# A change to a kernel

A Trainium2 kernel in raw Bass. Each change is traced through the code before it is run; then its result is given, and at the end why.

## The inputs

From the reference program:

~~~python
kernel_name = 'mk_perceiver_d1_seqx_r4_df94c9'
~~~

The reference program's inputs, by name, type and shape:

~~~text
x: float32 [1, 128, 256]
ctx_1024: float32 [1, 12544, 256]
L0_xattn_ln_l_w: float32 [256]
L0_xattn_ln_l_b: float32 [256]
L0_xattn_ln_c_w: float32 [256]
L0_xattn_ln_c_b: float32 [256]
L0_xattn_Wq: float32 [256, 1024]
L0_xattn_Wkv: float32 [256, 2048]
L0_xattn_Wo: float32 [1024, 256]
L0_xattn_bo: float32 [256]
L0_attn_Wq: float32 [256, 256]
L0_attn_bq: float32 [256]
L0_attn_Aq: float32 [8, 256]
L0_attn_Bq: float32 [256, 8]
L0_attn_Wk: float32 [256, 256]
L0_attn_bk: float32 [256]
L0_attn_Ak: float32 [8, 256]
L0_attn_Bk: float32 [256, 8]
L0_attn_Wv: float32 [256, 256]
L0_attn_bv: float32 [256]
L0_attn_Av: float32 [8, 256]
L0_attn_Bv: float32 [256, 8]
L0_attn_Wo: float32 [256, 256]
L0_attn_bo: float32 [256]
L0_attn_Ao: float32 [8, 256]
L0_attn_Bo: float32 [256, 8]
L0_ffn_weight: float8_e4m3fn [256, 256]
L0_ffn_weight_scale: float32 []
L0_ffn_bias: float32 [256]
~~~

## The kernel

This version passes the check below. Parts that the changes do not touch are left out, as marked.

~~~python
from contextlib import ExitStack
import numpy as np
import concourse.bass as bass
from concourse import mybir
ALU = mybir.AluOpType
ACT = mybir.ActivationFunctionType
AX_X = mybir.AxisListType.X
F32 = mybir.dt.float32
F32R = mybir.dt.float32r
BF16 = mybir.dt.bfloat16
U8 = mybir.dt.uint8
U16 = mybir.dt.uint16
I32 = mybir.dt.int32
FP16 = mybir.dt.float16
P = 128
EPS = 1e-5
FP8_MAX = 448.0
# ... lines 18 to 22 left out
):
    _, N, D = x.shape
    PAIRS = ctx.shape[0]
    H, DH = Wo.shape[1], Wo.shape[0]
    INNER = H * DH
    KD = D // P
    TILES = 2 * PAIRS
    S = TILES * P
    MI = INNER // P
    PASSES = 2
    HP = H // PASSES
    CH = 2
    HC = HP // CH
    CW = HC * P
    IH = INNER // PASSES
    ALL = PASSES * TILES
    SCALE = DH ** -0.5
    MH = MI // PASSES
    CM = MH // CH
    SLOTS = 4
    EXP_LO, EXP_HI = (float(np.float32(np.exp(np.float64(s)))) for s in (-11.0, 11.0))
    AH = 16
    AD = D // AH
    R = aAq.shape[0]
    HT = P // AD
    assert N == P and D == 2 * P and ctx.shape[1:] == (P, 2, D)
    with ExitStack() as stack:
        def sb(name, shape, dt=F32):
            return stack.enter_context(nc.sbuf_tensor(name, shape, dt))
        def sem(name):
            return stack.enter_context(nc.semaphore(name))
        wide = [stack.enter_context(nc.psum_tensor(f"wide{n}", [P, 2, 512], F32)) for n in range(4)]
        bank = [wide[n // 2][:, n % 2, :] for n in range(8)]
        acc = [bank[m][:, :].rearrange("p (a n q) -> p a n q", a=2, n=2) for m in range(MH)]
# ... lines 57 to 63 stand in the diff
        foldT = sb("foldT", [P, KD, D])
        lat = sb("lat", [P, D])
# ... lines 66 to 77 left out
        diff = [sb(f"diff{s}", [P, KD, 2 * P]) for s in range(2)]
        d_hi, d_lo = ([sb(f"{n}{s}", [P, KD, 2 * P], F32R) for s in range(2)] for n in ("d_hi", "d_lo"))
        ex = [sb(f"ex{b}", [P, HP, P]) for b in range(2)]
        ph = [sb(f"ph{b}", [P, HP, 2, P], F32R) for b in range(2)]
        vhl = [sb(f"vhl{b}", [P, HP, 2, DH], F32R) for b in range(2)]
# ... lines 83 to 93 stand in the diff
        f_sum = sb("f_sum", [P, D])
        identb = sb("identb", [P, P], BF16)
        ones_row = sb("ones_row", [1, P])
        neg_half, half_pow = sb("neg_half", [P, 2]), sb("half_pow", [P, 2])
        warm = sb("warm", [P, 1])
        head_mask = sb("head_mask", [P, HT])
        col_all = sb("col_all", [P, 6 * KD])
        lat_w, lat_b, ctx_w, ctx_b, abq_col, abk_col = (col_all[:, n * KD:(n + 1) * KD] for n in range(6))
        neg_w = sb("neg_w", [P, KD])
        stats = sb("stats", [P, 6])
        mv = sb("mv", [P, 2])
        veps = sb("veps", [P, 1])
        rstd = sb("rstd", [P, 1])
        c_stats = [sb(f"c_stats{b}", [P, 6]) for b in range(2)]
        c_mv = [sb(f"c_mv{s}", [P, 2, 2]) for s in range(2)]
        c_rstd = [sb(f"c_rstd{s}", [P, 2]) for s in range(SLOTS)]
        c_veps = [sb(f"c_veps{s}", [P, 2]) for s in range(2)]
# ... lines 111 to 139 stand in the diff
        s_x = sem("x_loaded")
        s_cols = sem("cols_loaded")
        s_wq = [sem(f"wq_half{n}_loaded") for n in range(PASSES)]
        s_wk = [sem(f"wk_half{n}_loaded") for n in range(PASSES)]
        s_wv = [sem(f"wv_half{n}_loaded") for n in range(PASSES)]
        s_wo = sem("wo_loaded")
        s_late = sem("late_weights_loaded")
        s_const = sem("pool_constants_ready")
        s_dstep = sem("dve_step_done")
        s_pstep = sem("pool_step_done")
        s_var = sem("variance_ready")
        s_rstd = sem("rstd_ready")
# ... lines 152 to 164 left out
        s_wvlo = sem("folded_wv_lo_ready")
# ... lines 166 to 180 left out
        s_vlo = sem("values_lo_ready")
        s_scores = sem("scores_ready")
        s_exp = sem("exp_ready")
        s_clip = sem("probs_clipped")
        s_phi = sem("probs_hi_ready")
        s_plo = sem("probs_lo_ready")
        s_den = sem("denominators_added")
# ... lines 188 to 213 stand in the diff
        s_apT2 = sem("self_probsT_bank_2_ready")
        s_apv = sem("self_outputs_computed")
        s_ao = sem("self_outputs_normalised")
# ... lines 217 to 225 stand in the diff
        s_ffn = sem("fp8_linear_computed")
        s_y = sem("y_ready")
        s_out = sem("out_stored")
        LATE = 16 * (1 + 4 * 3 + 2 + 3)
        def row(v):
            return v.rearrange("(a d) -> a d", a=1)
        def rows(w):
            return w.rearrange("(k p) n -> p k n", p=P)
        x_rows = x.rearrange("a n d -> (a n) d")
# ... lines 235 to 241 stand in the diff
            for p in range(PASSES):
                pair(p, 0, 0)
                with eng.Fori(1, 1 + LOOPED, UNROLL) as i:
                    for u in range(UNROLL):
                        pair(p, i + u, 1 + u)
                for i in range(1 + LOOPED, PAIRS):
                    pair(p, i, i)
        def half_1(t, k, a):
            return t[:, k, CH * CW:2 * CH * CW].rearrange("p (c a q) -> p c a q", c=CH, a=2)[:, :, a, :]
# ... lines 251 to 257 stand in the diff
            if isinstance(i, int) and i + ahead >= PAIRS:
# ... lines 259 to 264 left out
        def _(sp):
# ... lines 266 to 294 left out
            def late(dst, src):
# ... lines 296 to 304 stand in the diff
            def pair(p, i, phase):
                gp = p * PAIRS + i
                static = isinstance(i, int)
                ended = static and p == PASSES - 1
                if not (ended and i + 4 >= PAIRS):
                    over = static and i + 4 >= PAIRS
# ... lines 311 to 336 left out
        def _(pool):
# ... lines 338 to 371 left out
            def pair(p, i, phase):
# ... lines 373 to 378 left out
                if not (static and p == 0 and i == 0):
                    pool.wait_ge(s_exp, 2 * CH * gp)
                    pool.wait_ge(s_vlo, 2 * gp)
                if p == 0 and not over:
                    ctx_rstd(gp + 3, s3, s3_4, i + 3)
                else:
# ... lines 385 to 394 stand in the diff
            def mm3(dst, hi, lo, mhi, mlo, start, stop):
                pe.matmul(dst, hi, mhi, start=start, stop=False)
                pe.matmul(dst, hi, mlo, start=False, stop=False)
                return pe.matmul(dst, lo, mhi, start=False, stop=stop)
            def values(p, gp, s, b, first=False):
                g = 2 * gp + b
                if b == 0:
                    pe.wait_ge(s_dlo, gp + 1)
# ... lines 403 to 409 left out
            def scores(p, gp, s, b, c, first=False):
                g = 2 * gp + b
                if not first:
                    pe.wait_ge(s_exp, CH * (g - 1) + c + 1)
                cols = slice((p * CH + c) * CW, (p * CH + c + 1) * CW)
                keys = slice(b * P, (b + 1) * P)
                for k in range(KD):
# ... lines 417 to 434 stand in the diff
                        ins = pe.matmul(dst[:, n * D:(n + 1) * D], wkv[:, 0, half, k, m * P:(m + 1) * P], foldT[:, k, :],
# ... lines 436 to 497 left out
            def pair(p, i, phase):
                gp = p * PAIRS + i
                static = isinstance(i, int)
                for b in range(2):
                    next_p = p + 1 if static and i == PAIRS - 1 and b == 1 else p
                    first = static and i == 0 and b == 0
                    last = static and i == PAIRS - 1 and b == 1
                    ended = last and p == PASSES - 1
                    if next_p > p and not ended:
                        pe.wait_ge(s_wvlo, KD * PASSES)
                        pe.wait_ge(s_qklo, 2 * KD * CH)
                    if not ended:
# ... lines 510 to 516 stand in the diff
                            pe.wait_ge(s_wk[1], 16)
                        else:
                            pe.wait_ge(s_wkE, CH + extra)
# ... lines 520 to 528 left out
                    if p == 0 and extra in VALUE_STEPS:
                        n = extra - VALUE_STEPS[0]
                        if n:
                            pe.wait_ge(s_wvlo, KD + n)
                        else:
# ... lines 534 to 607 stand in the diff
                    ins = pe.transpose(bank[n][:, j * P:(j + 1) * P], a_p[:, 4 * n + j, :], ident[:, :])
                ins.then_inc(s_apTp, 1)
# ... lines 610 to 647 stand in the diff
                ins = pe.transpose(fq_bank[:, k * P:(k + 1) * P], f_q[:, k * P:(k + 1) * P], identb[:, :])
            ins.then_inc(s_fqTp, 1)
            pe.wait_ge(s_fqT, 1)
            pe.wait_ge(s_fwT, 1)
# ... lines 652 to 655 left out
        def _(act):
# ... lines 657 to 684 left out
            def exps(g, s4, b, c, used=True):
                act.wait_ge(s_scores, CH * g + c + 1)
                if used and c == 0:
                    act.wait_ge(s_den, g - 1)
                act.activation(ex[b][:, c * HC:(c + 1) * HC, :], sc_bank[c][:, :].rearrange("p (h q) -> p h q", h=HC),
                               ACT.Exp, scale=c_rstd[s4][:, b:b + 1]).then_inc(s_exp, 1)
            def p_high(g, b, used=True):
                act.wait_ge(s_clip, g + 1)
# ... lines 693 to 701 stand in the diff
            for k in range(KD):
                act.activation(latT[:, k, :], LAT_BANK[:, k * P:(k + 1) * P], ACT.Identity, bias=lat_b[:, k:k + 1],
                               scale=lat_w[:, k:k + 1]).then_inc(s_latT, 1)
# ... lines 705 to 723 left out
            def pair(p, i, phase):
                gp = p * PAIRS + i
                static = isinstance(i, int)
                ended = static and p == PASSES - 1
                begun = static and p == 0 and i == 0
                for b in range(2):
                    g = 2 * gp + b
                    more1 = not (ended and i == PAIRS - 1 and b == 1)
# ... lines 732 to 738 stand in the diff
                        v_high(g + 1, s4, 1 - b, used=not (begun and b == 0))
                        for c in range(CH):
                            exps(g + 1, s4, 1 - b, c, used=not (begun and b == 0))
                    if b == 0 and not (ended and i + 2 >= PAIRS):
                        s2 = slot(p, phase, 2, 2)
                        act.wait_ge(s_row[s2], (gp + (2 - s2)) * 16 + 32 * s2)
                        act.wait_ge(s_scores, 2 * CH * (gp + 1))
                        act.copy(d_hi[s2][:, :, :], diff[s2][:, :, :]).then_inc(s_dhi, 1)
# ... lines 747 to 760 left out
            def effective_weights(n):
                act.wait_ge(s_awp[n], 1)
# ... lines 763 to 795 stand in the diff
            act.dma_start(out_rows, y[:, :]).then_inc(s_out, 16)
        @block.vector
        def _(dve):
            count = [0]
            def link(ins):
                count[0] += 1
                ins.then_inc(s_dstep, 1)
                dve.wait_ge(s_dstep, count[0])
            nvar = [0]
            def normalise(dst, src):
                nvar[0] += 1
                link(dve.bn_stats(stats[:, :], src[:, :]))
                link(dve.bn_aggr(mv[:, :], stats[:, :]))
                dve.tensor_scalar(veps[:, :], mv[:, 1:2], EPS, None, ALU.add).then_inc(s_var, 1)
                dve.wait_ge(s_rstd, nvar[0])
                return dve.tensor_scalar(dst[:, :], src[:, :], mv[:, 0:1], rstd[:, 0:1], ALU.subtract, ALU.mult)
# ... lines 812 to 823 left out
            def v_low(g, s4, b):
                dve.wait_ge(s_vhi, g + 1)
                dve.scalar_tensor_tensor(vhl[b][:, :, 1, :], v_bank[:, :].rearrange("p (h d) -> p h d", h=HP),
                                         c_rstd[s4][:, b:b + 1], vhl[b][:, :, 0, :].bitcast(F32), ALU.mult, ALU.subtract)\
                   .then_inc(s_vlo, 1)
            def difference(s4, s):
                dve.tensor_tensor(diff[s][:, :, :], t_pair[s4][:, 0:KD, :],
                                  t_pair[s4][:, KD, :].unsqueeze(1).to_broadcast([P, KD, 2 * P]), ALU.subtract)\
                   .then_inc(s_diff, 1)
# ... lines 833 to 838 stand in the diff
                   .then_inc(s_plo, 1)
            def add_den(p, g, b, first):
                dve.wait_ge(s_clip, g + 1)
                if first:
                    dve.tensor_copy(den[p], ex[b][:, :, :]).then_inc(s_den, 1)
                else:
                    dve.wait_ge(s_den, g)
                    dve.tensor_tensor(den[p], den[p], ex[b][:, :, :], ALU.add).then_inc(s_den, 1)
# ... lines 847 to 903 left out
            def pair(p, i, phase):
# ... lines 905 to 910 left out
                for b in range(2):
# ... lines 912 to 916 left out
                    if b == 0 and not (ended and i + 3 >= PAIRS):
                        dve.wait_ge(s_tin[s3_4], landed(p, i, phase, 3, SLOTS))
                        dve.wait_ge(s_dlo, gp + 2)
                        difference(s3_4, s3)
                    if b == 1 and not (ended and i + 2 >= PAIRS):
# ... lines 922 to 939 stand in the diff
                        ctx_aggr(s3, 1)
                        ctx_veps(gp + 3, s3)
                    extra = step_of(p, i, b)
                    if p == 0 and extra in QK_STEPS:
                        n = extra - QK_STEPS[0]
                        dve.wait_ge(s_qkhi, KD * CH + n + 1)
                        dve.tensor_tensor(half_1(qk_lo, n // 2, n % 2), side_bank[:, :].rearrange("p (c q) -> p c q", c=CH),
                                          half_1(qk_hi, n // 2, n % 2).bitcast(F32), ALU.subtract).then_inc(s_qklo, 1)
# ... lines 948 to 1022 stand in the diff
            dve.tensor_tensor(f_q[:, :], f_sum[:, :], f_magic[:, :], ALU.subtract).then_inc(s_fq, 1)
# ... lines 1024 to 1028 left out
PRE = "L0_xattn_"
_OUTS = [((1, 128, 256), 'float32')]
def kernel(**inputs):
# ... lines 1032 to 1034 left out
    given = {name: np.asarray(v) for name, v in inputs.items()}
    D = given["x"].shape[-1]
    ctx = given["ctx_1024"]
    S = ctx.shape[1]
    INNER = given[PRE + "Wq"].shape[1]
    DH = 64
# ... lines 1041 to 1044 left out
    first = np.broadcast_to(ctx.reshape(S // (2 * P), 1, 1, 2 * P, D)[..., 0], (S // (2 * P), P, 1, 2 * P))
    vectors = [given[n] for n in (PRE + "ln_l_w", PRE + "ln_l_b", PRE + "ln_c_w", PRE + "ln_c_b",
                                  "L0_attn_bq", "L0_attn_bk")]
    laid = dict(
        x=given["x"], ctx=pairs, ctxT=np.concatenate([keys_T, first], axis=2),
        cols=np.concatenate([v.reshape(D // P, P).T for v in vectors], axis=1),
        Wq=halves(given[PRE + "Wq"]), Wk=halves(given[PRE + "Wkv"][:, 0:INNER]),
# ... lines 1052 to 1063 stand in the diff
        arrays[f"in_{name}_dram"] = a
        args[name] = nc.dram_tensor(f"in_{name}_dram", a.shape, mybir.dt.from_np(a.dtype), kind="ExternalInput").ap()
# ... lines 1066 to 1071 left out
~~~

## The check

Each version is built for the chip and then run in the instruction-level simulator with its race detector on. The run must end, and the outputs must be finite and agree with the reference within bounds. A version can fail by a data race, a semaphore race, a deadlock, NaN or inf, wrong values, a read of memory that it has not written, or a refusal by the build. The simulator fills memory that was never written with NaN and refuses most reads of bytes that still belong to an earlier tile. The race detector takes semaphore waits and drains, with what follows from them, as order. Queue order serves between TensorE's matmuls and transposes, except in the row-tile case below; on another engine it does not order a compute instruction's write after an earlier compute instruction's read, whatever the distance. It also counts as data races, when nothing orders them, two engines on one PSUM bank and 32-partition quadrant, reads included; two matmuls from different row tiles of one tiling mode into one bank and quadrant; and two Pool instructions in which different Q7 cores both read or both write the same 16 partitions, the cores being counted from each operand's start partition. A wait on an engine's compute instruction covers its earlier compute instructions. Most reads of SBUF or PSUM bytes last written under another tensor's name are refused, padding included.

## Change 1, to the kernel above

~~~diff
--- before.py
+++ after.py
@@ -57,7 +57,7 @@
         sc_bank, v_bank, side_bank = bank[4:6], bank[6], bank[7]
         KEY_BANK, Q_BANK, LAT_BANK = (bank[0], bank[1]), (bank[7], bank[5]), bank[4]
         QK_WIDE = ((wide[1], wide[0]), (wide[3], wide[1]))
-        DEN_BANK = (bank[4], bank[5])
+        WO_BANK = (bank[4], bank[5], v_bank, side_bank)
         align_pad = sb("align_pad", [P, 32])
         ident = sb("ident", [P, P])
         x_sb = sb("x_sb", [P, D])
@@ -83,11 +83,12 @@
         den_all = sb("den_all", [P, PASSES, HP, P])
         den = [den_all[:, p, :, :] for p in range(PASSES)]
         osum = [[sb(f"osum{p}{c}", [P, 2, CM, P]) for c in range(CH)] for p in range(PASSES)]
-        rden = [sb(f"rden{c}", [P, CW]) for c in range(CH)]
-        a_k1 = sb("a_k1", [P, P])
+        rden = [sb(f"rden{p}", [P, HP]) for p in range(PASSES)]
+        x1 = sb("x1", [P, D])
+        bo_all = sb("bo_all", [P, D])
+        par_mask = sb("par_mask", [P, 2])
         ones_sq = sb("ones_sq", [P, P])
         f_bytes = sb("f_bytes", [P, KD, D], U8)
-        f_w = sb("f_w", [P, KD, D], BF16)
         f_wT = sb("f_wT", [P, KD, D], BF16)
         aw = [sb(f"aw{n}", [P, KD, D]) for n in "qkvo"]
         f_b = sb("f_b", [P, D])
@@ -111,29 +112,30 @@
         rstd_all, sig_all = (sb(n, [P, TILES]) for n in ("rstd_all", "sig_all"))
         av = sb("av", [P, AH, AD + 1])
         a_max = sb("a_max", [P, AH])
+        a_bias = sb("a_bias", [P, AH])
         a_recip = sb("a_recip", [P, AH])
         amax = sb("amax", [P, 1])
+        f_top = sb("f_top", [P, 1])
         f_xs = sb("f_xs", [P, 1])
         f_inv = sb("f_inv", [P, 1])
         f_row_scale = sb("f_row_scale", [P, 1])
         f_ws = sb("f_ws", [P, 1])
         f_q = sb("f_q", [P, D], BF16)
         f_qT = sb("f_qT", [P, KD, P], BF16)
-        bo_row = sb("bo_row", [1, D])
         aa_all = sb("aa_all", [R, 4 * D])
         aa = [aa_all[:, n * D:(n + 1) * D] for n in range(4)]
         abT = [sb(f"abT{n}", [R, D]) for n in "qkvo"]
         abv_row, abo_row = sb("abv_row", [1, D]), sb("abo_row", [1, D])
         wo2 = wkv[:, :, :, :, :].rearrange("p a n k m -> p (a n k m)").rearrange("p (h d) -> p h d", h=H)
-        akT = den_all[:, :, :, :].rearrange("p n h q -> p (n h q)").rearrange("p (k h t) -> p k h t", k=KD, h=HT)
+        akT = den[0][:, 0:2 * KD, :].rearrange("p (k a) t -> p k a t", k=KD)
         a_p = wq[:, :, :, :].rearrange("p n k m -> p (n k m)").rearrange("p (h t) -> p h t", h=AH)
         t_flat = t_all[:, :, :, :].rearrange("p s k q -> p (s k q)")
         a_pT = t_flat[:, 0:AH * P].rearrange("p (h t) -> p h t", h=AH)
         t_rest = t_flat[:, AH * P:AH * P + 2 * KD * D].bitcast(U16).rearrange("p (n k d) -> p n k d", n=4, k=KD)
         f_u, f_mag, f_sgn, f_h = (t_rest[:, n, :, :] for n in range(4))
         awE = x_pair
-        x1, hn, x2, x2b = (ex[0][:, 2 * n:2 * n + 2, :].rearrange("p h q -> p (h q)") for n in range(4))
-        fn, fv, f_pow, f_magic = diff[0][:, 0, :], diff[0][:, 1, :], diff[1][:, 0, :], diff[1][:, 1, :]
+        hn, f_c, x2, x2b = (ex[0][:, 2 * n:2 * n + 2, :].rearrange("p h q -> p (h q)") for n in range(4))
+        fv, f_pow, f_magic = diff[0][:, 1, :], diff[1][:, 0, :], diff[1][:, 1, :]
         y = lat
         hT, aqT, aoT = latT, qT[:, 0:KD, :], qT[:, KD:2 * KD, :]
         ao = wkE[:, 0, :].rearrange("p (h d) -> p h d", h=AH)
@@ -188,26 +190,27 @@
         s_pv = sem("pv_done")
         s_part = sem("output_parts_copied")
         s_save = sem("outputs_saved")
-        s_denp = sem("denominators_on_all_partitions")
+        s_acc = sem("last_output_sums_done")
+        s_denp = sem("denominators_by_query")
         s_rden = sem("denominators_inverted")
-        s_osn = sem("outputs_normalised")
+        s_wop = sem("heads_projected")
+        s_x1 = sem("heads_added_to_x")
         s_lora = sem("loraA_scaled")
         s_awp = [sem(f"attn_weights_{n}_computed") for n in "qkvo"]
         s_awE = [sem(f"attn_weights_{n}_ready") for n in "qkvo"]
-        s_xattn = sem("cross_attention_computed")
         s_hn = sem("h_normalised")
         s_hTp = sem("h_transposed")
         s_hT = sem("hT_ready")
         s_akp = sem("self_k_computed")
         s_aqp = sem("self_q_computed")
-        s_ak1 = sem("self_kT_heads_8_15_with_bias")
         s_avp = sem("self_v_computed")
         s_aqT = sem("self_qT_ready")
-        s_akT = [sem(f"self_kT_half{m}_ready") for m in range(KD)]
+        s_akT = sem("self_kT_halves_ready")
         s_av = sem("self_v_ready")
         s_ascore = sem("self_scores_computed")
         s_amax = sem("self_max_ready")
         s_ashift = sem("self_scores_shifted")
+        s_abias = sem("self_max_negated_and_scaled")
         s_aexp = sem("self_exp_ready")
         s_apTp = sem("self_probs_transposed")
         s_apT = sem("self_probsT_banks_0_1_3_ready")
@@ -217,9 +220,7 @@
         s_aoTp = sem("self_outputs_transposed")
         s_aoT = sem("self_outputsT_ready")
         s_attn = sem("self_attention_computed")
-        s_fw = sem("fp8_weights_decoded")
-        s_fwTp = sem("fp8_weights_transposed")
-        s_fwT = sem("fp8_weightsT_ready")
+        s_fwT = sem("fp8_weights_decoded")
         s_fq = sem("fp8_rows_rounded")
         s_fqTp = sem("fp8_rows_transposed")
         s_fqT = sem("fp8_rowsT_ready")
@@ -235,7 +236,8 @@
         out_rows = out.rearrange("a n d -> (a n) d")
         CHUNK_M = [range(c * CM, (c + 1) * CM) for c in range(CH)]
         block = stack.enter_context(nc.Block())
-        AW_BANK = (0, 6, 3, 3)
+        AW_BANK = (3, 0, 3, 2)
+        PLAIN = (0, 2)
         UNROLL = 4
         LOOPED = 40
         def passes(eng, pair):
@@ -251,7 +253,9 @@
         def step_of(p, i, b):
             return 2 * (i - LOOPED - 1) + b if isinstance(i, int) and i > LOOPED else -1
         KEY_STEPS, QK_STEPS, VALUE_STEPS = range(0, 2), range(2, 6), range(6, 8)
-        DEN_STEPS, WO_STEPS = range(0, 2), range(4, 8)
+        DEN_STEP, WO_STEPS, LORA_STEP = 0, range(1, 1 + HP), 1 + HP
+        def place(m, a):
+            return m // CM * HC + a * CM + m % CM
         def slot(p, phase, ahead, n):
             return (p * PAIRS + phase + ahead) % n
         def stored(p, i, ahead):
@@ -296,9 +300,9 @@
                 sp.dma_start(dst, src, allow_slow_non_contiguous=True).then_inc(s_late, 16)
             scale_all = bass.AP(f_scale.tensor, 0, [[0, P], [1, 1]])
             bias_all = bass.AP(f_bias.tensor, 0, [[0, P], [1, D]])
-            late_loads = [(bo_row[:, :], row(bo))]
+            late_loads = [(bo_all[:, :], bass.AP(bo.tensor, 0, [[0, P], [1, D]]))]
             for n, (w, a, b_) in enumerate(((aWq, aAq, aBq), (aWk, aAk, aBk), (aWv, aAv, aBv), (aWo, aAo, aBo))):
-                late_loads += [(aw[n][:, :, :], rows(w)), (aa[n], a), (abT[n][:, :], b_.rearrange("d r -> r d"))]
+                late_loads += [(aw[n][:, :, :], rows(w)), (aa[n], a), (abT[n][:, :], b_)]
             late_loads += [(abv_row[:, :], row(abv)), (abo_row[:, :], row(abo)),
                            (f_bytes[:, :, :], rows(f_weight.bitcast(U8))), (f_ws[:, :], scale_all), (f_b[:, :], bias_all)]
             assert 16 * len(late_loads) == LATE
@@ -385,10 +389,6 @@
                     ctx_again(s3_4, i + 3 - PAIRS if over else i + 3)
             passes(pool, pair)
             inv_sqrt(2)
-            pool.wait_ge(s_ak1, 1)
-            pool.wait_ge(s_const, 5)
-            pool.tensor_tensor(akT[:, 1, :, :], a_k1[:, :].unsqueeze(1).to_broadcast([P, HT, P]),
-                               head_mask[:, :].unsqueeze(2).to_broadcast([P, HT, P]), ALU.mult).then_inc(s_akT[1], 1)
             inv_sqrt(3)
         @block.tensor
         def _(pe):
@@ -417,18 +417,32 @@
                     ins = mm3(sc_bank[c][:, :], d_hi[s][:, k, keys], d_lo[s][:, k, keys], qk_hi[:, k, cols],
                               qk_lo[:, k, cols], k == 0, k == KD - 1)
                 ins.then_inc(s_scores, 1)
-            def weighted_sum(gp, b, start, stop, saved=0):
+            def weighted_sum(gp, b, start, stop, saved=0, ended=False):
                 g = 2 * gp + b
-                pe.wait_ge(s_plo, g + 1)
+                if not ended:
+                    pe.wait_ge(s_plo, g + 1)
                 pe.wait_ge(s_vlo, g + 1)
                 for m in range(MH):
+                    if ended and m % CM == 0:
+                        pe.wait_ge(s_plo, g + 1 + m // CM)
                     if saved:
                         pe.wait_ge(s_save, saved - MH + m + 1)
                     for a in range(2):
-                        at = m // CM * HC + a * CM + m % CM
                         ins = pe.matmul(acc[m][:, a, :, :], vhl[b][:, 2 * m + a, :, :].rearrange("p n d -> p (n d)"),
-                                        ph[b][:, at, :, :], start=start and a == 0, stop=stop and a == 1)
-                ins.then_inc(s_pv, 1)
+                                        ph[b][:, place(m, a), :, :], start=start and a == 0, stop=stop and a == 1)
+                    if ended:
+                        ins.then_inc(s_acc, 1)
+                if not ended:
+                    ins.then_inc(s_pv, 1)
+            def denominators(dst, by_head, start, stop):
+                for h in range(HP):
+                    ins = pe.matmul(dst[:, h:h + 1], by_head[:, h, :], ones_sq[:, 0:1], start=start and h == 0,
+                                    stop=stop and h == HP - 1)
+                if stop:
+                    ins.then_inc(s_denp, 1)
+            def project(p, m, a, dst):
+                pe.matmul(dst, osum[p][m // CM][:, a, m % CM, :], wo2[:, p * HP + 2 * m + a, :], start=True, stop=True)\
+                  .then_inc(s_wop, 1)
             def key_fold(half, ms, dst):
                 for n, m in enumerate(ms):
                     for k in range(KD):
@@ -510,7 +524,13 @@
                         values(next_p, gp + b, slot(p, phase, b, 2), 1 - b)
                         for c in range(CH):
                             scores(next_p, gp + b, slot(p, phase, b, 2), 1 - b, c)
-                    weighted_sum(gp, b, first, last, saved=p * MH if first else 0)
+                    if ended:
+                        pe.wait_ge(s_vlo, ALL)
+                        pe.wait_ge(s_den, ALL - 1)
+                        denominators(v_bank, den[1], True, False)
+                        pe.wait_ge(s_clip, ALL + 1)
+                        denominators(v_bank, ex[b], False, True)
+                    weighted_sum(gp, b, first, last, saved=p * MH if first else 0, ended=ended)
                     extra = step_of(p, i, b)
                     if p == 0 and extra in KEY_STEPS:
                         if extra == 0:
@@ -534,74 +554,73 @@
                             pe.wait_ge(s_wv[1], 16)
                             pe.wait_ge(s_qklo, 2 * KD * CH)
                         value_fold(1, n, side_bank)
-                    if p == 1 and extra in DEN_STEPS:
-                        denominators_0(extra)
+                    if p == 1 and extra == DEN_STEP:
+                        pe.wait_ge(s_const, 4)
+                        pe.wait_ge(s_wvlo, KD * PASSES)
+                        denominators(side_bank, den[0], True, True)
                     if p == 1 and extra in WO_STEPS:
-                        n = extra - WO_STEPS[0]
-                        if n == 0:
-                            pe.wait_ge(s_late, LATE)
+                        h = extra - WO_STEPS[0]
+                        if h == 0:
                             pe.wait_ge(s_wo, 32)
-                            pe.wait_ge(s_osn, CH)
-                            pe.matmul(side_bank[:, 0:D], ones_row[:, :], bo_row[:, :], start=True, stop=False)
-                        project(0, n // 2, range((n % 2) * 2, (n % 2) * 2 + 2))
-            def denominators_0(c):
-                if c == 0:
-                    pe.wait_ge(s_const, 4)
-                    pe.wait_ge(s_wvlo, KD * PASSES)
-                else:
-                    pe.wait_ge(s_rden, c)
-                pe.wait_ge(s_den, TILES)
-                pe.matmul(side_bank[:, :], ones_sq[:, :], den[0][:, c * HC:(c + 1) * HC, :], start=True, stop=True)\
-                  .then_inc(s_denp, 1)
-            def project(p, c, ats):
-                for at in ats:
-                    a, m = at // CM, c * CM + at % CM
-                    ins = pe.matmul(side_bank[:, 0:D], osum[p][c][:, a, m % CM, :], wo2[:, p * HP + 2 * m + a, :],
-                                    start=False, stop=(p == 1 and (c, at) == (CH - 1, HC - 1)))
+                            pe.wait_ge(s_save, MH)
+                            pe.wait_ge(s_rden, 1)
+                        else:
+                            pe.wait_ge(s_x1, h + 1)
+                        project(0, h // 2, h % 2, side_bank[:, h % 2 * D:(h % 2 + 1) * D])
+            passes(pe, pair)
+            def weights_plain(n):
+                pe.matmul(bank[AW_BANK[n]][:, :], ident[:, :], aw[n][:, :, :].rearrange("p k d -> p (k d)"),
+                          start=True, stop=False)
+            def weights_lora(n):
+                for k in range(KD):
+                    ins = pe.matmul(bank[AW_BANK[n]][:, k * D:(k + 1) * D], aa[n][:, k * P:(k + 1) * P], abT[n][:, :],
+                                    start=False, stop=(k == KD - 1))
+                ins.then_inc(s_awp[n], 1)
+            def busy(dst, n):
+                for _ in range(n):
+                    pe.matmul(dst[:, 0:P], ident[:, :], ident[:, :], start=True, stop=True)
+            def projected(n, m, dst):
+                for k in range(KD):
+                    ins = pe.matmul(dst, awE[n][:, k, m * P:(m + 1) * P], hT[:, k, :], start=(k == 0), stop=(k == KD - 1))
                 return ins
-            passes(pe, pair)
-            def effective_weights(n):
-                for k in range(KD):
-                    for m in range(KD):
-                        dst = bank[AW_BANK[n]][:, k * D + m * P:k * D + (m + 1) * P]
-                        pe.matmul(dst, aw[n][:, m, k * P:(k + 1) * P], ident[:, :], start=True, stop=False,
-                                  is_transpose=True)
-                        ins = pe.matmul(dst, aa[n][:, k * P:(k + 1) * P], abT[n][:, m * P:(m + 1) * P],
-                                        start=False, stop=True)
-                ins.then_inc(s_awp[n], 1)
-            pe.wait_ge(s_exp, CH * ALL)
-            pe.wait_ge(s_den, ALL)
-            for c in range(CH):
-                pe.matmul(DEN_BANK[c][:, :], ones_sq[:, :], den[1][:, c * HC:(c + 1) * HC, :], start=True, stop=True)\
-                  .then_inc(s_denp, 1)
+            for m in range(MH):
+                pe.wait_ge(s_save, PASSES * MH - MH + m + 1)
+                if m == 0:
+                    pe.wait_ge(s_rden, 2)
+                for a in range(2):
+                    project(1, m, a, WO_BANK[m][:, a * D:(a + 1) * D])
+            pe.wait_ge(s_late, LATE)
             pe.wait_ge(s_lora, 1)
-            effective_weights(1)
-            for c in range(CH):
-                pe.wait_ge(s_osn, CH + c + 1)
-                ins = project(1, c, range(HC))
-            ins.then_inc(s_xattn, 1)
-            effective_weights(0)
+            weights_plain(0)
+            weights_lora(0)
+            weights_plain(1)
             pe.wait_ge(s_hn, 1)
             for k in range(KD):
                 ins = pe.transpose(bank[1][:, k * P:(k + 1) * P], hn[:, k * P:(k + 1) * P], ident[:, :])
             ins.then_inc(s_hTp, 1)
+            weights_lora(1)
             pe.wait_ge(s_hT, 1)
-            for n, banks, done in ((1, (3, 1), s_akp), (0, (2, 2), s_aqp)):
-                pe.wait_ge(s_awE[n], 1)
-                for m in range(KD):
-                    for k in range(KD):
-                        ins = pe.matmul(bank[banks[m]][:, m * P:(m + 1) * P], awE[n][:, k, m * P:(m + 1) * P],
-                                        hT[:, k, :], start=(k == 0), stop=(k == KD - 1))
-                ins.then_inc(done, 1)
+            pe.wait_ge(s_awE[0], 1)
+            for m in range(KD):
+                ins = projected(0, m, bank[1][:, (2 + m) * P:(3 + m) * P])
+            ins.then_inc(s_aqp, 1)
+            pe.wait_ge(s_awE[1], 1)
+            for m in range(KD):
+                ins = projected(1, m, bank[2][:, m * P:(m + 1) * P])
+            ins.then_inc(s_akp, 1)
+            weights_plain(2)
             pe.wait_ge(s_aqT, 1)
-            for n in range(4):
-                m, half = n // 2, n % 2
-                if half == 0:
-                    pe.wait_ge(s_akT[m], 1)
-                pe.matmul(bank[4 + n][:, :], aqT[:, m, :],
-                          akT[:, m, 4 * half:4 * half + 4, :].rearrange("p h t -> p (h t)"),
-                          start=True, stop=True).then_inc(s_ascore, 1)
-            effective_weights(2)
+            for m in range(KD):
+                pe.wait_ge(s_akT, m + 1)
+                for r in range(4):
+                    rows_r = slice(32 * r, 32 * r + 32)
+                    ins = pe.matmul(bank[4 + r][:, 2 * m * P:2 * (m + 1) * P], aqT[rows_r, m, :],
+                                    akT[rows_r, m, :, :].rearrange("p a t -> p (a t)"), start=True, stop=True)
+                    if m == KD - 1:
+                        ins.then_inc(s_ascore, 1)
+            weights_lora(2)
+            weights_plain(3)
+            weights_lora(3)
             def transposed_probs(n):
                 pe.wait_ge(s_aexp, n + 1)
                 for j in range(4):
@@ -610,38 +629,34 @@
             transposed_probs(0)
             transposed_probs(1)
             pe.wait_ge(s_awE[2], 1)
-            pe.wait_ge(s_ashift, 2)
+            pe.wait_ge(s_aexp, 1)
             for k in range(KD):
-                pe.matmul(bank[5][:, 0:D], hT[:, k, :], awE[2][:, k, :], start=(k == 0), stop=False)
-            pe.matmul(bank[5][:, 0:D], ones_row[:, :], abv_row[:, :], start=False, stop=True).then_inc(s_avp, 1)
+                pe.matmul(bank[4][:, 0:D], hT[:, k, :], awE[2][:, k, :], start=(k == 0), stop=False)
+            pe.matmul(bank[4][:, 0:D], ones_row[:, :], abv_row[:, :], start=False, stop=True).then_inc(s_avp, 1)
+            pe.wait_ge(s_awE[3], 1)
             transposed_probs(2)
             transposed_probs(3)
             pe.wait_ge(s_av, 1)
-            for h in range(AH):
-                if h % 4 == 0:
-                    pe.wait_ge(*((s_apT, 1), (s_apT, 2), (s_apT2, 1), (s_apT, 3))[h // 4])
-                ins = pe.matmul(bank[4][:, h * (AD + 1):(h + 1) * (AD + 1)], a_pT[:, h, :], av[:, h, :],
+            for at in range(AH):
+                h = 8 * (at // 2 % 2) + 2 * (at // 4) + at % 2
+                if at % 4 == 0:
+                    pe.wait_ge(*((s_apT, 1), (s_apT, 2), (s_apT2, 1), (s_apT, 3))[at // 4])
+                ins = pe.matmul(bank[5][:, h * (AD + 1):(h + 1) * (AD + 1)], a_pT[:, at, :], av[:, h, :],
                                 start=True, stop=True)
             ins.then_inc(s_apv, 1)
-            effective_weights(3)
+            pe.matmul(bank[6][:, 0:D], ones_row[:, :], abo_row[:, :], start=True, stop=False)
+            busy(bank[7], 2)
             pe.wait_ge(s_ao, 1)
             for k in range(KD):
-                ins = pe.transpose(bank[5][:, k * P:(k + 1) * P],
+                ins = pe.transpose(bank[4][:, k * P:(k + 1) * P],
                                    ao[:, :, :].rearrange("p h d -> p (h d)")[:, k * P:(k + 1) * P], ident[:, :])
             ins.then_inc(s_aoTp, 1)
-            pe.matmul(bank[6][:, 0:D], ones_row[:, :], abo_row[:, :], start=True, stop=False)
+            busy(bank[7], 2)
             pe.wait_ge(s_aoT, 1)
-            pe.wait_ge(s_awE[3], 1)
             for k in range(KD):
                 ins = pe.matmul(bank[6][:, 0:D], aoT[:, k, :], awE[3][:, k, :], start=False, stop=(k == KD - 1))
             ins.then_inc(s_attn, 1)
-            pe.wait_ge(s_fw, 1)
-            fw_bank = bank[7][:, :].bitcast(BF16)
-            for m in range(KD):
-                for k in range(KD):
-                    ins = pe.transpose(fw_bank[:, k * D + m * P:k * D + (m + 1) * P], f_w[:, m, k * P:(k + 1) * P],
-                                       identb[:, :])
-            ins.then_inc(s_fwTp, 1)
+            busy(bank[7], 16)
             pe.wait_ge(s_fq, 1)
             fq_bank = bank[0][:, :].bitcast(BF16)
             for k in range(KD):
@@ -693,9 +708,18 @@
                 if used:
                     act.wait_ge(s_pv, g - 1)
                 act.copy(ph[b][:, :, 0, :], ex[b][:, :, :]).then_inc(s_phi, 1)
+            def p_high_last(g, b):
+                act.wait_ge(s_pv, g - 1)
+                for c in range(CH):
+                    act.wait_ge(s_clip, g + 1 + c)
+                    heads = slice(c * HC, (c + 1) * HC)
+                    act.copy(ph[b][:, heads, 0, :], ex[b][:, heads, :]).then_inc(s_phi, 1)
             def save_part(p):
-                act.wait_ge(s_pv, TILES * (p + 1))
+                if p == 0:
+                    act.wait_ge(s_pv, TILES)
                 for m in range(MH):
+                    if p > 0:
+                        act.wait_ge(s_acc, m + 1)
                     act.copy(osum[p][m // CM][:, :, m % CM, :], acc[m][:, :, 0, :]).then_inc(s_part, 1)
             act.wait_ge(s_cols, 16)
             act.wait_ge(s_latTp, 1)
@@ -732,7 +756,10 @@
                     s4 = slot(p, phase, b, SLOTS)
                     if static and p > 0 and i == 0 and b == 0:
                         save_part(p - 1)
-                    p_high(g, b, used=not begun)
+                    if more1:
+                        p_high(g, b, used=not begun)
+                    else:
+                        p_high_last(g, b)
                     if b == 1 and more1:
                         act.wait_ge(s_crstd, stored(p, i, 1))
                     if more1:
@@ -763,33 +790,35 @@
                 act.copy(awE[n][:, :, :], bank[AW_BANK[n]][:, :].rearrange("p (k d) -> p k d", k=KD))\
                    .then_inc(s_awE[n], 1)
             def self_exp(n):
-                act.wait_ge(s_ashift, n + 1)
-                act.activation(a_p[:, 4 * n:4 * n + 4, :], a_p[:, 4 * n:4 * n + 4, :], ACT.Exp,
-                               scale=AD ** -0.5).then_inc(s_aexp, 1)
+                heads = slice(4 * n, 4 * n + 4)
+                if n in PLAIN:
+                    act.wait_ge(s_abias, PLAIN.index(n) + 1)
+                    for j in range(4):
+                        at = 4 * n + j
+                        ins = act.activation(a_p[:, at, :], bank[4 + n][:, j * P:(j + 1) * P], ACT.Exp,
+                                             bias=a_bias[:, at:at + 1], scale=AD ** -0.5)
+                else:
+                    act.wait_ge(s_ashift, n // 2 + 1)
+                    ins = act.activation(a_p[:, heads, :], a_p[:, heads, :], ACT.Exp, scale=AD ** -0.5)
+                ins.then_inc(s_aexp, 1)
+            effective_weights(0)
             effective_weights(1)
-            effective_weights(0)
-            act.wait_ge(s_late, LATE)
-            act.wait_ge(s_akp, 1)
-            act.activation(a_k1[:, :], bank[1][:, P:2 * P], ACT.Identity, bias=abk_col[:, 1:2], scale=1.0)\
-               .then_inc(s_ak1, 1)
             act.wait_ge(s_aqp, 1)
             for m in range(KD):
-                ins = act.activation(aqT[:, m, :], bank[2][:, m * P:(m + 1) * P], ACT.Identity,
+                ins = act.activation(aqT[:, m, :], bank[1][:, (2 + m) * P:(3 + m) * P], ACT.Identity,
                                      bias=abq_col[:, m:m + 1], scale=1.0)
             ins.then_inc(s_aqT, 1)
             self_exp(0)
+            effective_weights(2)
             self_exp(1)
-            effective_weights(2)
             self_exp(2)
+            effective_weights(3)
             self_exp(3)
             act.wait_ge(s_avp, 1)
             act.wait_ge(s_const, 6)
-            act.copy(av[:, :, 0:AD], bank[5][:, 0:D].rearrange("p (h d) -> p h d", h=AH)).then_inc(s_av, 1)
+            act.copy(av[:, :, 0:AD], bank[4][:, 0:D].rearrange("p (h d) -> p h d", h=AH)).then_inc(s_av, 1)
             act.wait_ge(s_apTp, 3)
             act.copy(a_pT[:, 8:12, :], bank[2][:, :].rearrange("p (h t) -> p h t", h=4)).then_inc(s_apT2, 1)
-            effective_weights(3)
-            act.wait_ge(s_fwTp, 1)
-            act.copy(f_wT[:, :, :], bank[7][:, 0:D].bitcast(BF16).rearrange("p (k d) -> p k d", k=KD)).then_inc(s_fwT, 1)
             act.wait_ge(s_fqTp, 1)
             act.copy(f_qT[:, :, :], bank[0][:, 0:P].bitcast(BF16).rearrange("p (k q) -> p k q", k=KD)).then_inc(s_fqT, 1)
             act.wait_ge(s_y, 1)
@@ -833,6 +862,18 @@
             def clip(g, b):
                 dve.wait_ge(s_exp, CH * g + CH)
                 dve.tensor_scalar(ex[b][:, :, :], ex[b][:, :, :], EXP_LO, EXP_HI, ALU.max, ALU.min).then_inc(s_clip, 1)
+            def clip_last(g, b):
+                for c in range(CH):
+                    heads = slice(c * HC, (c + 1) * HC)
+                    dve.wait_ge(s_exp, CH * g + c + 1)
+                    dve.tensor_scalar(ex[b][:, heads, :], ex[b][:, heads, :], EXP_LO, EXP_HI, ALU.max, ALU.min)\
+                       .then_inc(s_clip, 1)
+            def p_low_last(g, b):
+                for c in range(CH):
+                    heads = slice(c * HC, (c + 1) * HC)
+                    dve.wait_ge(s_phi, g + 1 + c)
+                    dve.tensor_tensor(ph[b][:, heads, 1, :], ex[b][:, heads, :], ph[b][:, heads, 0, :].bitcast(F32),
+                                      ALU.subtract).then_inc(s_plo, 1)
             def p_low(g, b):
                 dve.wait_ge(s_phi, g + 1)
                 dve.tensor_tensor(ph[b][:, :, 1, :], ex[b][:, :, :], ph[b][:, :, 0, :].bitcast(F32), ALU.subtract)\
@@ -922,18 +963,24 @@
                         d_low(gp + 2, slot(p, phase, 2, 2))
                     if b == 0 and new_stats:
                         ctx_stats(gp + 3, landed(p, i, phase, 3, SLOTS), s3_4, 0)
-                    p_low(g, b)
+                    if more1:
+                        p_low(g, b)
+                    else:
+                        p_low_last(g, b)
                     if b == 1 and more1:
                         dve.wait_ge(s_crstd, stored(p, i, 1))
                     if more1:
                         v_low(g + 1, s4, 1 - b)
-                    add_den(p, g, b, first=static and i == 0 and b == 0)
+                    if more1:
+                        add_den(p, g, b, first=static and i == 0 and b == 0)
                     if b == 0 and new_stats:
                         ctx_stats(gp + 3, landed(p, i, phase, 3, SLOTS), s3_4, 1)
                     if b == 0 and new_stats:
                         dve.wait_ge(s_cst, 2 * gp + 8)
                         dve.wait_ge(s_crstd, stored(p, i, 1))
-                    if more1:
+                    if ended and over and b == 0:
+                        clip_last(g + 1, 1 - b)
+                    elif more1:
                         clip(g + 1, 1 - b)
                     if b == 0 and new_stats:
                         ctx_aggr(s3, 0)
@@ -948,75 +995,91 @@
                     if p == 0 and extra in VALUE_STEPS:
                         n = extra - VALUE_STEPS[0]
                         wv_low(KD + n, 1, n, side_bank)
-                    if p == 1 and extra in DEN_STEPS:
-                        inverse(extra, side_bank)
-                        normalised(0, extra)
-                    if p == 1 and extra == DEN_STEPS[-1] + 1:
+                    if p == 1 and extra == DEN_STEP:
                         dve.wait_ge(s_late, LATE)
+                        dve.tensor_tensor(x1[:, :], x_sb[:, :], bo_all[:, :], ALU.add).then_inc(s_x1, 1)
+                        inverse(0, side_bank)
+                    if p == 1 and extra in WO_STEPS:
+                        h = extra - WO_STEPS[0]
+                        add_head(0, h // 2, h % 2, side_bank[:, h % 2 * D:(h % 2 + 1) * D])
+                    if p == 1 and extra == LORA_STEP:
                         dve.tensor_scalar(aa_all[:, :], aa_all[:, :], LORA_SCALE, None, ALU.mult).then_inc(s_lora, 1)
             def save(p):
                 for m in range(MH):
                     part = osum[p][m // CM][:, :, m % CM, :]
                     dve.wait_ge(s_part, MH * p + m + 1)
                     dve.tensor_tensor(part, part, acc[m][:, :, 1, :], ALU.add).then_inc(s_save, 1)
-            def inverse(n, src):
-                dve.wait_ge(s_denp, n + 1)
-                dve.reciprocal(rden[n % CH][:, :], src[:, :]).then_inc(s_rden, 1)
-            def normalised(p, c):
-                dve.wait_ge(s_rden, CH * p + c + 1)
-                dve.wait_ge(s_save, MH * p + CM * (c + 1))
-                flat = osum[p][c][:, :, :, :].rearrange("p a m q -> p (a m q)")
-                dve.tensor_tensor(flat, flat, rden[c][:, :], ALU.mult).then_inc(s_osn, 1)
+            def inverse(p, src):
+                dve.wait_ge(s_denp, p + 1)
+                dve.reciprocal(rden[p][:, :], src[:, 0:HP]).then_inc(s_rden, 1)
+            def add_head(p, m, a, src):
+                n, at = p * HP + 2 * m + a, place(m, a)
+                dve.wait_ge(s_rden, p + 1)
+                dve.wait_ge(s_wop, n + 1 if p == 0 else p * HP + 2 * m + 2)
+                dve.wait_ge(s_x1, n + 1)
+                dve.scalar_tensor_tensor(x1[:, :], src, rden[p][:, at:at + 1], x1[:, :], ALU.mult, ALU.add)\
+                   .then_inc(s_x1, 1)
             passes(dve, pair)
-            for c in range(CH):
-                inverse(CH + c, DEN_BANK[c])
+            inverse(1, v_bank)
             save(PASSES - 1)
-            for c in range(CH):
-                normalised(PASSES - 1, c)
+            for m in range(MH):
+                for a in range(2):
+                    add_head(1, m, a, WO_BANK[m][:, a * D:(a + 1) * D])
             def fp8_weights():
                 link(dve.tensor_copy(f_u[:, :, :], f_bytes[:, :, :]))
                 dve.tensor_scalar(f_mag[:, :, :], f_u[:, :, :], 0x7F, 7, ALU.bitwise_and, ALU.logical_shift_left)
                 link(dve.tensor_scalar(f_sgn[:, :, :], f_u[:, :, :], 0x80, 8, ALU.bitwise_and, ALU.logical_shift_left))
                 link(dve.tensor_tensor(f_h[:, :, :], f_mag[:, :, :], f_sgn[:, :, :], ALU.bitwise_or))
-                dve.tensor_scalar(f_w[:, :, :], f_h[:, :, :].bitcast(FP16), 256.0, None, ALU.mult).then_inc(s_fw, 1)
+                dve.tensor_scalar(f_wT[:, :, :], f_h[:, :, :].bitcast(FP16), 256.0, None, ALU.mult).then_inc(s_fwT, 1)
             def per_head(t, n, w):
                 return t.unsqueeze(2).to_broadcast([P, n, w])
+            dve.wait_ge(s_x1, 1 + INNER // DH)
+            normalise(hn, x1).then_inc(s_hn, 1)
             dve.tensor_copy(identb[:, :], ident[:, :])
-            fp8_weights()
-            dve.wait_ge(s_xattn, 1)
-            link(dve.tensor_tensor(x1[:, :], x_sb[:, :], side_bank[:, 0:D], ALU.add))
-            normalise(hn, x1).then_inc(s_hn, 1)
             dve.wait_ge(s_hTp, 1)
             dve.tensor_copy(hT[:, :, :], bank[1][:, 0:D].rearrange("p (k q) -> p k q", k=KD)).then_inc(s_hT, 1)
             dve.wait_ge(s_const, 5)
-            dve.wait_ge(s_akp, 1)
-            dve.scalar_tensor_tensor(akT[:, 0, :, :], bank[3][:, 0:P].unsqueeze(1).to_broadcast([P, HT, P]),
-                                     abk_col[:, 0:1], per_head(head_mask[:, :], HT, P), ALU.add, ALU.mult)\
-               .then_inc(s_akT[0], 1)
+            link(dve.tensor_reduce(par_mask[:, :], head_mask[:, :].rearrange("p (j a) -> p a j", a=2), AX_X, ALU.add))
+            fp8_weights()
+            for m in range(KD):
+                dve.wait_ge(s_akp, 1)
+                dve.scalar_tensor_tensor(akT[:, m, :, :], bank[2][:, m * P:(m + 1) * P].unsqueeze(1).to_broadcast([P, 2, P]),
+                                         abk_col[:, m:m + 1], per_head(par_mask[:, :], 2, P), ALU.add, ALU.mult)\
+                   .then_inc(s_akT, 1)
             for n in range(4):
                 s_view = bank[4 + n][:, :].rearrange("p (h t) -> p h t", h=4)
                 dve.wait_ge(s_ascore, n + 1)
                 dve.tensor_reduce(a_max[:, 4 * n:4 * n + 4], s_view, AX_X, ALU.max).then_inc(s_amax, 1)
                 dve.wait_ge(s_amax, n + 1)
-                dve.tensor_tensor(a_p[:, 4 * n:4 * n + 4, :], s_view, per_head(a_max[:, 4 * n:4 * n + 4], 4, P),
-                                  ALU.subtract).then_inc(s_ashift, 1)
+                if n in PLAIN:
+                    dve.tensor_scalar(a_bias[:, 4 * n:4 * n + 4], a_max[:, 4 * n:4 * n + 4], -AD ** -0.5, None, ALU.mult)\
+                       .then_inc(s_abias, 1)
+                else:
+                    dve.tensor_tensor(a_p[:, 4 * n:4 * n + 4, :], s_view, per_head(a_max[:, 4 * n:4 * n + 4], 4, P),
+                                      ALU.subtract).then_inc(s_ashift, 1)
             for n in (0, 1, 3):
                 dve.wait_ge(s_apTp, n + 1)
                 dve.tensor_copy(a_pT[:, 4 * n:4 * n + 4, :], bank[n][:, :].rearrange("p (h t) -> p h t", h=4))\
                    .then_inc(s_apT, 1)
             dve.wait_ge(s_apv, 1)
-            o = bank[4][:, 0:AH * (AD + 1)].rearrange("p (h v) -> p h v", v=AD + 1)
+            o = bank[5][:, 0:AH * (AD + 1)].rearrange("p (h v) -> p h v", v=AD + 1)
             link(dve.reciprocal(a_recip[:, :].unsqueeze(2), o[:, :, AD:AD + 1]))
             dve.tensor_tensor(ao[:, :, :], o[:, :, 0:AD], per_head(a_recip[:, :], AH, AD), ALU.mult).then_inc(s_ao, 1)
             dve.wait_ge(s_aoTp, 1)
-            dve.tensor_copy(aoT[:, :, :], bank[5][:, 0:D].rearrange("p (k q) -> p k q", k=KD)).then_inc(s_aoT, 1)
+            dve.tensor_copy(aoT[:, :, :], bank[4][:, 0:D].rearrange("p (k q) -> p k q", k=KD)).then_inc(s_aoT, 1)
             dve.wait_ge(s_attn, 1)
             link(dve.tensor_tensor(x2[:, :], x1[:, :], bank[6][:, 0:D], ALU.add))
-            link(normalise(fn, x2))
-            link(dve.tensor_reduce(amax[:, :], fn[:, :], AX_X, ALU.max, apply_absolute_value=True))
-            link(dve.tensor_scalar(f_xs[:, :], amax[:, :], 1e-12, 1.0 / FP8_MAX, ALU.max, ALU.mult))
+            nvar[0] += 1
+            link(dve.bn_stats(stats[:, :], x2[:, :]))
+            link(dve.bn_aggr(mv[:, :], stats[:, :]))
+            dve.tensor_scalar(veps[:, :], mv[:, 1:2], EPS, None, ALU.add).then_inc(s_var, 1)
+            link(dve.tensor_scalar(f_c[:, :], x2[:, :], mv[:, 0:1], None, ALU.subtract))
+            link(dve.tensor_reduce(amax[:, :], f_c[:, :], AX_X, ALU.max, apply_absolute_value=True))
+            dve.wait_ge(s_rstd, nvar[0])
+            link(dve.tensor_scalar(f_top[:, :], amax[:, :], rstd[:, 0:1], 1e-12, ALU.mult, ALU.max))
+            link(dve.tensor_scalar(f_xs[:, :], f_top[:, :], 1.0 / FP8_MAX, None, ALU.mult))
             link(dve.reciprocal(f_inv[:, :], f_xs[:, :]))
-            link(dve.tensor_scalar(fv[:, :], fn[:, :], f_inv[:, 0:1], None, ALU.mult))
+            link(dve.tensor_scalar(fv[:, :], f_c[:, :], rstd[:, 0:1], f_inv[:, 0:1], ALU.mult, ALU.mult))
             link(dve.tensor_scalar(f_pow[:, :].bitcast(I32), fv[:, :].bitcast(I32), 0x7F800000, None, ALU.bitwise_and))
             link(dve.tensor_scalar(f_magic[:, :], f_pow[:, :], 2.0 ** -6, 1.5 * 2.0 ** 20, ALU.max, ALU.mult))
             link(dve.tensor_tensor(f_sum[:, :], fv[:, :], f_magic[:, :], ALU.add))
@@ -1052,12 +1115,12 @@
         Wv=halves(given[PRE + "Wkv"][:, INNER:2 * INNER]),
         Wo=given[PRE + "Wo"].reshape(INNER // DH, DH, D).transpose(1, 0, 2), bo=given[PRE + "bo"])
     for n in "qkvo":
-        laid["aW" + n] = given["L0_attn_W" + n]
+        laid["aW" + n] = given["L0_attn_W" + n].T
         if n in "vo":
             laid["ab" + n] = given["L0_attn_b" + n]
         laid["aA" + n] = given["L0_attn_A" + n]
-        laid["aB" + n] = given["L0_attn_B" + n]
-    laid.update(f_weight=given["L0_ffn_weight"], f_scale=given["L0_ffn_weight_scale"], f_bias=given["L0_ffn_bias"])
+        laid["aB" + n] = given["L0_attn_B" + n].T
+    laid.update(f_weight=given["L0_ffn_weight"].T, f_scale=given["L0_ffn_weight_scale"], f_bias=given["L0_ffn_bias"])
     arrays, args = {}, {}
     for name, v in laid.items():
         a = np.ascontiguousarray(v)
~~~

### Trace

1. The hunks in order.
- Banks: `DEN_BANK` becomes `WO_BANK` (banks 4 to 7).
- SBUF: `rden` becomes [P,HP] per pass; `x1`, `bo_all`, `par_mask`, `a_bias` and `f_top` are new; `a_k1`, `f_w` and `bo_row` go. `akT` moves into `den[0]`, `f_c` into `ex[0]`.
- Semaphores: `s_acc`, `s_wop`, `s_x1` and `s_abias` are new; `s_fwT` moves to DVE.
- Constants: `AW_BANK`, `PLAIN`, `DEN_STEP`, `WO_STEPS`, `LORA_STEP`, `place`.
- SP: `bo` is broadcast over partitions, `b_` is loaded straight.
- Pool: its half of `akT` goes.
- PE: split last `weighted_sum`, `denominators` by query, `project` per head, new tail with row-tiled scores.
- ACT: `p_high_last`, `save_part` on `s_acc`, `self_exp` from PSUM.
- DVE: `clip_last`, `p_low_last`, `add_head`, new tail.
- Host: transposes of aW, aB and `f_weight`.

2. Space. Removed per partition: `rden` 2×CW×4 bytes, `a_k1` 512, `f_w` 1024, `bo_row` 1024. Added: `x1` 1024, `bo_all` 1024 and small columns. The total shrinks.

3. Last tile, g = ALL-1, b = 1. `clip_last` increments `s_clip` twice, so it ends at ALL+1. `p_high_last` waits `g + 1 + c`, that is ALL then ALL+1; `s_phi` and `s_plo` likewise end at ALL+1. PE waits `s_plo, g + 1 + m // CM`, and `place(m, a)` stays in heads of chunk `m // CM`. Each wait names the chunk it reads. `clip_last` on chunk 0 may run while ACT writes chunk 1, on disjoint columns.

4. Is `clip_last` called once? Its guard is `ended and over and b == 0`; DVE's `over` is in lines left out. If it meant the last pair only, the count in step 3 holds; if it reached earlier pairs, `s_clip` would run ahead. The printed lines do not decide this. The shape of the guard, where `ended` alone marks the last pass, fits the last pair.

5. Denominators. `add_den` is skipped for the last tile, so `s_den` stops at ALL-1. PE waits `s_den, ALL - 1`, then adds `ex[b]` after `s_clip` ALL+1; `exps` needs at most `g - 1` = ALL-2. The output goes to `v_bank` after `s_vlo` ALL, so ACT and DVE are finished with it. Only h == 0 carries `start`; it clears the bank's bits, so by the Trainium skill's PSUM page the other columns overwrite first and the `ex` call accumulates. `denominators(den[0])` lands as [query, head], which matches `rden[p][:, at:at + 1]` with `at = place(m, a)`.

6. Can the outputs be saved too early? The ended sum increments `s_acc` after each m instead of `s_pv`, and `save_part(1)` waits `s_acc, m + 1`. PE then works on bank m+1 while ACT reads bank m. DVE adds the second half after `s_part`. No shared bank at one time.

7. Heads of pass 0. `s_x1` is 1 after x+bo. Head 0 waits `s_rden` 1 and `s_save` MH; head h waits `s_x1, h + 1`, so DVE has read the preceding half before PE writes the same bank. `add_head` n waits `s_wop` n+1 and `s_x1` n+1, which orders the in-place `x1`.
Pass 1: PE fills both halves of `WO_BANK[m]`, DVE waits `s_wop` HP+2m+2. `v_bank` is reused only after `s_rden` 2, `side_bank` after `s_save`, a later DVE instruction than the pass-0 reads. The total is 1+H, equal to `1 + INNER // DH`.

8. Do the steps exist? LORA_STEP = 1+HP; with INNER = 1024 (HP = 8) it is 9, i = 45, b = 1. The old last step was 7, i = 44. PAIRS is not printed; a PAIRS of 45 would leave `s_lora` unset. The DVE wait on `s_late` also moves from step 2 to step 0, against SP lines that are left out. Both remain small risks.

9. Effective weights. `weights_plain` is ident.T @ aw with `start=True` over 512 fp32, one bank; lora adds with start False. Host `.T` makes aw[p,k,n] = W[n,kP+p], what the old transposes made; `abT` is [R,D] directly.
Banks: n=0 in 3, n=1 in 0, n=2 in 3 after `s_awE[0]`, n=3 in 2 after `s_akT` 2. Bank 1 takes hn transposed in columns 0–255, then q in 256–511 after `s_hT`. Each reader is waited for.

10. Row-tiled scores. K = 32 at partitions 32r, output in bank 4+r, so concurrent row tiles have separate banks; m = 0 and 1 share a row tile. Later, is `ones_row` (row tile 0) into bank 6 a conflict with r = 2? PE has passed `s_aexp` 4, whose chain runs through `s_ascore` 3, so it is ordered. Bank 4 takes `ones_row` from the same row tile.
Head order: bank r, column 2m+a gives at = 4r+2m+a and head 8m+2r+a; `h = 8 * (at // 2 % 2) + 2 * (at // 4) + at % 2` agrees. `par_mask` sums `head_mask` over even or odd heads, linked before `akT`.

11. Softmax. For n = 0 and 2, ACT computes exp(scale·x − scale·max); `-AD ** -0.5` is negative. ACT reads bank 4+n after DVE has moved to the next bank, with `s_abias` counts 1 and 2; DVE's shift counts 1 and 2 match `n // 2 + 1`. PE writes bank 4 after `s_aexp` 1, bank 5 after 2, bank 6 and 7 after 4.

12. Tail order. ACT goes eff0, eff1, q, exp0, eff2, exp1, exp2, eff3, exp3, av; PE issues lora2 and lora3 before any wait that needs eff2 or eff3. Transposed probabilities reuse bank 0 after `s_awE[1]`, 1 after `s_aqT`, 2 after `s_awE[3]`, 3 after `s_awE[2]`. Pool's removed waits leave inv_sqrt(2) and (3), answering `s_var` 2 and 3; the hand-written `nvar` matches. No cycle appears.

13. FFN. `f_wT` is written by DVE from transposed bytes after linked steps, and `s_fwT` is waited by PE. `f_c`, `amax` and `f_top` are each linked; `rstd` is read after `s_rstd`. amax·rstd equals the old maximum up to rounding. The old `x1` in `ex[0]` is now `hn`, written after `s_x1`'s wait covers earlier DVE reads.

14. The riskiest new access is PE's row-tiled scores in banks 4 to 7, closed by one bank per row tile and `s_hn` after the last `add_head`. Unseen `over`, PAIRS and the late-load placement hold the remaining doubt. No printed line leads to a fault, so a pass is forecast.

Verdict before the run: it passes the check (chance of passing: 77 in 100).

### Result

The version passed the check. It also gave the right result on a Trainium2 chip.

## Why change 1 passed

A near version failed with a data race:

~~~text
PsumBankConflict: PSUM bank conflict (core 0): DVE READ(wide2) and the earlier PE WRITE(wide2) both use PSUM bank 4, partitions 0-31, and nothing orders them: the earlier instruction is PE instruction #5216 and engine DVE is only synchronized with PE instructions through #5215.
Prior Instruction I-2722 :  PE Matmult out=[dt.float32@wide2_set+256:[[1024, 128], [1, 256]]] in=[dt.float32@wkv_set+2304:[[4096, 128], [1, 256]], dt.float32@osum10_set+256:[[512, 128], [1, 128]]] start_tensor_calc=True stop_tensor_calc=True tile_size=(128, 128) tile_position=(0, 0)  update:S[heads_projected]++1
[cut]
~~~

From that version to this one (the hunks that bear on the fault; 5 others are left out):

~~~diff
--- before.py
+++ after.py
@@ -1013,5 +1016,5 @@
                 n, at = p * HP + 2 * m + a, place(m, a)
                 dve.wait_ge(s_rden, p + 1)
-                dve.wait_ge(s_wop, n + 1)
+                dve.wait_ge(s_wop, n + 1 if p == 0 else p * HP + 2 * m + 2)
                 dve.wait_ge(s_x1, n + 1)
                 dve.scalar_tensor_tensor(x1[:, :], src, rden[p][:, at:at + 1], x1[:, :], ALU.mult, ALU.add)\
~~~

The easiest place to break is the last pass's projection: PE puts two heads side by side in one bank, `WO_BANK[m][:, a * D:(a + 1) * D]`, while DVE drains the halves. The line that keeps it right is `dve.wait_ge(s_wop, n + 1 if p == 0 else p * HP + 2 * m + 2)`.

The message's write, at `wide2_set+256` from `osum10_set+256` with `update:S[heads_projected]++1`, fits `project(1, 0, 1)`, the second half of bank 4. Its reader is most likely the first `add_head(1, 0, 0, ...)`. With HP = 8, that head has n = 8, so the near version's `dve.wait_ge(s_wop, n + 1)` waited for 9, reached by `project(1, 0, 0)`. This agrees with "only synchronized with PE instructions through #5215". DVE could read columns 0 to 255 while #5216 wrote 256 to 511.

The changed wait gives 8 + 0 + 2 = 10, so both matmuls are done first. For m = 3 it gives 16, the total count.

The rule is in the message and in the Trainium skill's PSUM page: two engines on one bank and quadrant collide even at disjoint columns, and the chip raises an error instead of stalling. The near version on a chip: not run.

The trace in hindsight. The forecast was right. Step 7 decided it: "PE fills both halves of `WO_BANK[m]`, DVE waits `s_wop` HP+2m+2" is the very line whose weaker form raced. It did not spell out that m = 0 needs 10 where 9 would leave the second half open.

Step 4 rested on DVE's left-out `over`. Step 8 rested on the unprinted PAIRS and on SP's left-out late loads. The pass settles these: the `s_clip` count holds, `LORA_STEP` 9 (i = 45, b = 1) is reached, and the earlier `s_late` wait ends.

To carry over. When a change packs two matmul results into one PSUM bank for another engine to drain, and nothing holds the second write back until the first half has been read, check that the reader's wait counts the last write into that bank, not only the half it reads.
